# First full raw-Bass kernel: reflect-padded stencil residual, then block-wise masked softmax pooling over 2 × 2048 tokens on all five engines

A Trainium2 kernel in raw Bass, reviewed for correctness before it was run.

## The reference

~~~python
import numpy as np
import jax
import jax.numpy as jnp
def _softmax(x, axis=-1):
    return jax.nn.softmax(x, axis=axis)
def _gelu(x):
    return jax.nn.gelu(x, approximate=True)
def _silu(x):
    return jax.nn.silu(x)
def _sigmoid(x):
    return jax.nn.sigmoid(x)
def _layernorm(x, axis=-1, eps=1e-05):
    m = jnp.mean(x, axis=axis, keepdims=True)
    v = jnp.var(x, axis=axis, keepdims=True)
    return (x - m) / jnp.sqrt(v + eps)
def _scatter_add(tgt, idx, src, axis=0):
    return tgt.at[idx].add(src)
def _segment_sum(src, seg, n):
    return jax.ops.segment_sum(src, seg, n)
kernel_name = 'mk_cond_resid_d2_seqx_r2_80887e'
def setup_inputs(seed: int=0):
    np.random.seed(seed)
    _w = jnp.asarray
    def _rec_inputs():
        import jax
        import jax.numpy as jnp
        _rk = jax.random.key(seed)
        x = 0.5 + 0.2887 * jax.random.normal(jax.random.fold_in(_rk, 1), (2, 2048, 512), jnp.float32)
        _lenS = 2048 - jax.random.randint(jax.random.fold_in(_rk, 7), (2,), 0, max(1, 2048 // 4) + 1, jnp.int32)
        _lenS2 = 2048 - jax.random.randint(jax.random.fold_in(_rk, 8), (2,), 0, max(1, 2048 // 4) + 1, jnp.int32)
        condB_zX = jax.random.uniform(jax.random.fold_in(_rk, 11), (2,), jnp.float32, 0.0, 0.983423)
        condB_zY = jax.random.uniform(jax.random.fold_in(_rk, 12), (2,), jnp.float32, 0.0, 0.979075)
        condB_zR = jax.random.uniform(jax.random.fold_in(_rk, 13), (2,), jnp.float32, 0.0, 0.9968)
        itok_B_0_2 = jax.random.randint(jax.random.fold_in(_rk, 14), (2,), 0, 3, jnp.int32)
        return (x, condB_zX, condB_zY, condB_zR, itok_B_0_2)
    x, condB_zX, condB_zY, condB_zR, itok_B_0_2 = _rec_inputs()
    def _L0_cond_setup():
        import jax, jax.numpy as jnp
        import numpy as np
        key = jax.random.key(seed)
        k1, k2, k3, k4 = jax.random.split(key, 4)
        B, H, W = (64, 512, 512)
        return {'y': jax.random.uniform(k1, (B, H, W), dtype=jnp.float32), 'zX': jax.random.uniform(k2, (B, 1), dtype=jnp.float32), 'zY': jax.random.uniform(k3, (B, 1), dtype=jnp.float32), 'zR': jax.random.uniform(k4, (B, 1), dtype=jnp.float32), 'dx': 1, 'dy': 1}
    _L0_cond_all = _L0_cond_setup()
    _L0_cond_in = {k: v for k, v in _L0_cond_all.items() if k in ()}
    del _L0_cond_all
    def _L1_cond_setup():
        import jax, jax.numpy as jnp
        import numpy as np
        NEG_INF = -1e+30
        key = jax.random.key(seed)
        k1, k2, k3, k4, k5 = jax.random.split(key, 5)
        B, S, D, A = (16, 512, 512, 128)
        hidden = jax.random.normal(k1, (B, S, D), dtype=jnp.float32)
        W1 = jax.random.normal(k2, (D, A), dtype=jnp.float32) / np.sqrt(D)
        b1 = jax.random.normal(k3, (A,), dtype=jnp.float32) * 0.01
        v = jax.random.normal(k4, (A,), dtype=jnp.float32) / np.sqrt(A)
        prompt_type_ids = jax.random.randint(k5, (B,), 0, 3, dtype=jnp.int32)
        return {'hidden': hidden, 'W1': W1, 'b1': b1, 'v': v, 'prompt_type_ids': prompt_type_ids}
    _L1_cond_all = _L1_cond_setup()
    _L1_cond_in = {k: v for k, v in _L1_cond_all.items() if k in ('W1', 'b1', 'v')}
    del _L1_cond_all
    return {'x': x, 'condB_zX': condB_zX, 'condB_zY': condB_zY, 'condB_zR': condB_zR, 'itok_B_0_2': itok_B_0_2, 'L1_cond_W1': _L1_cond_in['W1'], 'L1_cond_b1': _L1_cond_in['b1'], 'L1_cond_v': _L1_cond_in['v']}
def reference(x, condB_zX, condB_zY, condB_zR, itok_B_0_2, L1_cond_W1, L1_cond_b1, L1_cond_v):
    import jax
    import jax.numpy as jnp
    def _L0_cond_ref(y, zX, zY, zR, dx, dy):
        import jax, jax.numpy as jnp
        import numpy as np
        yp_x = jnp.pad(y, ((0, 0), (0, 0), (1, 1)), mode='reflect')
        lap_x = (yp_x[:, :, :-2] - 2.0 * y + yp_x[:, :, 2:]) / (dx * dx)
        yp_y = jnp.pad(y, ((0, 0), (1, 1), (0, 0)), mode='reflect')
        lap_y = (yp_y[:, :-2, :] - 2.0 * y + yp_y[:, 2:, :]) / (dy * dy)
        du_dt = zX[:, :, None] * lap_x + zY[:, :, None] * lap_y + zR[:, :, None] * y * (1.0 - y)
        return du_dt
    def _L1_cond_ref(hidden, W1, b1, v, prompt_type_ids):
        import jax, jax.numpy as jnp
        import numpy as np
        NEG_INF = -1e+30
        B, S, D = hidden.shape
        attn_in = jnp.tanh(jnp.einsum('bsd,da->bsa', hidden, W1) + b1)
        scores = jnp.einsum('bsa,a->bs', attn_in, v)
        idx = jnp.arange(S)
        j = idx[:, None]
        l = idx[None, :]
        prefix_m = l <= j
        postfix_m = l >= j
        cloze_m = l != j
        pt = prompt_type_ids[:, None, None]
        mask = jnp.where(pt == 0, prefix_m[None], jnp.where(pt == 1, postfix_m[None], cloze_m[None]))
        masked_scores = jnp.where(mask, scores[:, None, :], NEG_INF)
        p = jax.nn.softmax(masked_scores, axis=-1)
        cnt = jnp.sum(mask, axis=-1).astype(hidden.dtype)
        pooled = jnp.einsum('bjl,bld->bjd', p, hidden) / cnt[..., None]
        return pooled
    x = x + _L0_cond_ref(x, condB_zX[:, None], condB_zY[:, None], condB_zR[:, None], 1, 1)
    x = x + _L1_cond_ref(x, L1_cond_W1, L1_cond_b1, L1_cond_v, itok_B_0_2)
    return x
_drawn_inputs = setup_inputs
def setup_inputs(seed=0):
    import zlib
    import numpy as np
    out = dict(_drawn_inputs(seed))
    spreads = {}
    factors = {}
    for name, (base, spread) in spreads.items():
        noise = np.random.default_rng([zlib.crc32(name.encode()), seed]).standard_normal(out[name].shape)
        drawn = base * np.exp(spread * noise) if base else spread * noise
        out[name] = jnp.asarray(drawn.astype(out[name].dtype))
    for name, factor in factors.items():
        out[name] = (out[name] * factor).astype(out[name].dtype)
    return out
~~~

## The kernel

A first version; none has passed the check yet.

The kernel computes x1 = x + stencil(x) tile by tile. PE applies a tridiagonal matmul with halo rows split into three bf16 pieces, Pool adds the left and right neighbours, ACT squares, and DVE combines. The attention scores follow from PE transposes, the W1 product and tanh. Each batch then runs a chain through one PSUM bank that forms block maxima, per-block weighted sums, row maxima and exponentials, so that a pooled row needs only its own block plus a 16-block summary. Hand-placed semaphores let batch 1's chain overlap batch 0's output.

~~~python
from contextlib import ExitStack
import concourse.bass as bass
from concourse import mybir
NB = 2
S = 2048
D = 512
A = 128
P = 128
NBLK = S // P
GB = 4
NGRP = NBLK // GB
TOT = NB * NBLK
DC = D // P
COPIES = P // NBLK
BIG = 1.0e30
CLAMP = 80.0
XS = 3
OS = 4
T_PART = {"hi": (0, 4, 6), "mid": (1, 5, 7), "lo": (2,)}
T_LAG = 2
W_LAG = 6
S_LAG = 8
CHAIN = 4 * (NGRP - 1) + S_LAG
B_LAG = 32
SLOTS = TOT + B_LAG
def build(nc, x, zX, zY, zR, itok, W1, b1, v, out):
    f32, bf16, i32 = mybir.dt.float32, mybir.dt.bfloat16, mybir.dt.int32
    ALU, ACT, AX = mybir.AluOpType, mybir.ActivationFunctionType, mybir.AxisListType
    ctx = ExitStack()
    with ctx:
        def sb(name, shape, dt=f32):
            return ctx.enter_context(nc.sbuf_tensor(name, shape, dt))
        def pb(name):
            return ctx.enter_context(nc.psum_tensor(name, [P, 512], f32))
        def sem(name):
            return ctx.enter_context(nc.semaphore(name))
        xin = sb("xin", [P, XS, GB, D + 2])
        x1 = sb("x1", [P, TOT, D])
        lr = sb("lr", [P, 2, GB, D])
        sq = sb("sq", [P, GB, D])
        x1T = sb("x1T", [P, 2, DC, GB * P])
        hT = sb("hT", [A, 2, GB * P])
        Pm = sb("Pm", [P, NB, NBLK, P])
        Wf = sb("Wf", [P, S])
        Wst = sb("Wst", [P, NB, S], bf16)
        Tf = sb("Tf", [P, D + 1])
        Th = sb("Th", [P, D + 1], bf16)
        Tm = sb("Tm", [P, D + 1], bf16)
        Tl = sb("Tl", [P, D + 1], bf16)
        Tst = sb("Tst", [P, NB, D + 2], bf16)
        TTr = sb("TTr", [P, DC, COPIES, NBLK])
        outs = sb("outs", [P, OS, D])
        halo = sb("halo", [96, NB, D])
        haloh = sb("haloh", [96, NB, D], bf16)
        halost = sb("halost", [96, NB, D], bf16)
        hsel = sb("hsel", [96, NBLK, P], bf16)
        ident = sb("ident", [P, P])
        offd = sb("offd", [P, P])
        tri = sb("tri", [P, NB, P])
        upper = sb("upper", [P, P])
        lower = sb("lower", [P, P])
        noteq = sb("noteq", [P, P])
        own = sb("own", [P, NB, P])
        W1s = sb("W1s", [P, DC, A])
        b1s = sb("b1s", [A, 1])
        vs = sb("vs", [A, 1])
        ones = sb("ones", [P, 1])
        one16 = sb("one16", [NBLK, P], bf16)
        eyeb = sb("eyeb", [NBLK, NBLK], bf16)
        repb = sb("repb", [NBLK, COPIES, NBLK], bf16)
        earlier = sb("earlier", [NBLK, NBLK], bf16)
        later = sb("later", [NBLK, NBLK], bf16)
        penF = sb("penF", [NBLK, NBLK])
        penB = sb("penB", [NBLK, NBLK])
        partrow = sb("partrow", [1, 3, P])
        part = sb("part", [P, 3])
        perm2 = sb("perm2", [P, 2, NBLK])
        permit = sb("permit", [P, NB, NBLK])
        permtmp = sb("permtmp", [P, NB, NBLK])
        posi = sb("posi", [P, NBLK], i32)
        pos = sb("pos", [P, NBLK])
        rpos = sb("rpos", [P, NBLK])
        cnt = sb("cnt", [P, NB, NBLK])
        z = sb("z", [P, 3, NB])
        ti = sb("ti", [P, NB], i32)
        tf = sb("tf", [P, NB])
        t = sb("t", [P, 3, NB])
        pen = sb("pen", [P, 3, NB])
        nt = sb("nt", [P, 2, NB])
        nzR = sb("nzR", [P, NB])
        cdia = sb("cdia", [P, NB])
        ssb = sb("ssb", [P, NB, NBLK])
        S16 = sb("S16", [NBLK, P])
        M16 = sb("M16", [NBLK, 1])
        Mb = sb("Mb", [NBLK, 1], bf16)
        Dm = sb("Dm", [NBLK, NBLK], bf16)
        Mr = sb("Mr", [P, NBLK + 1])
        earg = sb("earg", [P, NBLK])
        e = sb("e", [P, NBLK])
        erep = sb("erep", [P, COPIES, NBLK])
        RF = sb("RF", [NBLK, NBLK])
        RB = sb("RB", [NBLK, NBLK])
        Fb = sb("Fb", [NBLK, P + 1])
        Bb = sb("Bb", [NBLK, P + 1])
        m16 = sb("m16", [NBLK, P])
        mb = sb("mb", [NBLK, P], bf16)
        dc = sb("dc", [P, NB, NBLK])
        r = sb("r", [P, NB, NBLK])
        big = [pb(f"big{k}") for k in range(3)]
        tps = [pb(f"tps{k}") for k in range(2)]
        hps = pb("hps")
        sps = pb("sps")
        cps = pb("cps")
        s_x = [sem(f"s_x_slot{k}") for k in range(XS)]
        s_halo = sem("s_halo"); s_w1 = sem("s_w1"); s_small = sem("s_small")
        s_pool = sem("s_pool")
        s_pad = sem("s_pad"); s_lr = sem("s_lr"); s_sq = sem("s_sq")
        s_tri = sem("s_tri"); s_sel = sem("s_sel"); s_hst = sem("s_hst"); s_own = sem("s_own")
        s_cA = sem("s_cA"); s_cAp = sem("s_cAp")
        s_ps = sem("s_ps"); s_lin = sem("s_lin"); s_x1 = sem("s_x1")
        s_tp = sem("s_tp"); s_xT = sem("s_xT"); s_h = sem("s_h"); s_hT = sem("s_hT"); s_s = sem("s_s")
        s_dve = sem("s_dve")
        s_ssb = sem("s_ssb"); s_sT = sem("s_sT"); s_M = sem("s_M"); s_Mr = sem("s_Mr")
        s_ea = sem("s_ea"); s_e = sem("s_e"); s_er = sem("s_er"); s_TT = sem("s_TT")
        s_TTr = sem("s_TTr"); s_Trep = sem("s_Trep"); s_Tf = sem("s_Tf"); s_Tst = sem("s_Tst")
        s_m = sem("s_m"); s_mr = sem("s_mr"); s_mrc = sem("s_mrc")
        s_pa = sem("s_pa"); s_pe = sem("s_pe"); s_P = sem("s_P")
        s_wa = sem("s_wa"); s_we = sem("s_we"); s_wm = sem("s_wm"); s_W = sem("s_W")
        s_den = sem("s_den"); s_r = sem("s_r")
        s_psB = sem("s_psB"); s_o = sem("s_o"); s_st = [sem(f"s_store{k}") for k in range(OS)]
        block = ctx.enter_context(nc.Block())
        def ring_user(k):
            return big[k % 3]
        fills = []
        for i in range(SLOTS):
            if i < TOT:
                fills.append(("A", i))
            if i >= B_LAG:
                fills.append(("B", i - B_LAG))
        fill_of = {f: k for k, f in enumerate(fills)}
        def free_bank(pe, k):
            if k >= 3:
                kind, i = fills[k - 3]
                pe.wait_ge(s_lin if kind == "A" else s_o, i + 1)
        @block.sync
        def _(sp):
            for g in range(TOT // GB):
                if g >= XS:
                    sp.wait_ge(s_lr, g - XS + 1)
                    sp.wait_ge(s_sq, GB * (g - XS + 1))
                    sp.wait_ge(s_ps, GB * (g - XS + 1))
                n, q = divmod(g, NGRP)
                src = x[n, q * GB * P:(q + 1) * GB * P, :].rearrange("(k p) d -> p k d", p=P)
                sp.dma_start(xin[:, g % XS, :, 1:D + 1], src).then_inc(s_x[g % XS], 16)
                if g == 0:
                    sp.dma_start(W1s[:, :, :], W1.rearrange("(c p) a -> p c a", p=P)).then_inc(s_w1, 16)
            for j in range(TOT):
                n, q = divmod(j, NBLK)
                sp.wait_ge(s_o, j + 1)
                sp.dma_start(out[n, q * P:(q + 1) * P, :], outs[:, j % OS, :]).then_inc(s_st[j % OS], 16)
            for k in range(OS):
                sp.wait_ge(s_st[k], 16 * (TOT // OS))
        @block.scalar
        def _(act):
            for k, zz in enumerate((zX, zY, zR)):
                act.dma_start(z[:, k, :], zz.rearrange("(a n) -> a n", a=1).to_broadcast([P, NB])).then_inc(s_small, 16)
            act.dma_start(ti[:, :], itok.rearrange("(a n) -> a n", a=1).to_broadcast([P, NB])).then_inc(s_small, 16)
            for q in range(3):
                for n in range(NB):
                    base = 32 * q
                    act.dma_start(halo[base:base + 1, n, :], x[n, 1:2, :]).then_inc(s_halo, 16)
                    act.dma_start(halo[base + 1:base + 16, n, :], x[n, P - 1:S - 1:P, :]).then_inc(s_halo, 16)
                    act.dma_start(halo[base + 16:base + 31, n, :], x[n, P:S:P, :]).then_inc(s_halo, 16)
                    act.dma_start(halo[base + 31:base + 32, n, :], x[n, S - 2:S - 1, :]).then_inc(s_halo, 16)
            act.dma_start(b1s[:, :], b1.rearrange("(p a) -> p a", a=1)).then_inc(s_w1, 16)
            act.dma_start(vs[:, :], v.rearrange("(p a) -> p a", a=1)).then_inc(s_w1, 16)
            def square(i):
                g, k = divmod(i, GB)
                act.wait_ge(s_x[g % XS], 16 * (g // XS + 1))
                if i >= GB:
                    act.wait_ge(s_x1, i - GB + 1)
                nc.scalar.activation(sq[:, k, :], xin[:, g % XS, k, 1:D + 1], ACT.Square).then_inc(s_sq, 1)
            def evac_T(i):
                g = i // GB
                act.wait_ge(s_tp, i + 1)
                if g >= 2:
                    act.wait_ge(s_h, g - 1)
                nc.scalar.activation(x1T[:, g % 2, :, (i % GB) * P:(i % GB + 1) * P],
                                     tps[i % 2][:, :].rearrange("p (c t) -> p c t", c=DC), ACT.Copy).then_inc(s_xT, 1)
            def tanh(g):
                act.wait_ge(s_h, g + 1)
                if g >= 2:
                    act.wait_ge(s_s, g - 1)
                nc.scalar.activation(hT[:, g % 2, :], hps[:, :], ACT.Tanh, bias=b1s[:, 0:1]).then_inc(s_hT, 1)
            def exp_e(n):
                act.wait_ge(s_ea, n + 1)
                if n >= 1:
                    act.wait_ge(s_TT, n)
                nc.scalar.activation(e[:, :], earg[:, :], ACT.Exp).then_inc(s_e, 1)
            def evac_m(n, g):
                act.wait_ge(s_mr, NGRP * n + g + 1)
                if n >= 1:
                    act.wait_ge(s_W, n)
                nc.scalar.activation(Wf[:, g * 512:(g + 1) * 512], cps[:, :], ACT.Copy).then_inc(s_mrc, 1)
            def exp_P(n, g):
                act.wait_ge(s_pa, NBLK * n + GB * (g + 1))
                w = Pm[:, n, GB * g:GB * (g + 1), :]
                nc.scalar.activation(w, w, ACT.Exp, scale=-1.0).then_inc(s_pe, 1)
            def exp_W(n):
                act.wait_ge(s_wa, n + 1)
                nc.scalar.activation(Wf[:, :], Wf[:, :], ACT.Exp, scale=-1.0).then_inc(s_we, 1)
            act.wait_ge(s_w1, 48)
            square(0)
            square(1)
            for i in range(SLOTS):
                if i + 2 < TOT:
                    square(i + 2)
                if T_LAG <= i < TOT + T_LAG:
                    evac_T(i - T_LAG)
                g, k = divmod(i - W_LAG, GB)
                if k == 0 and 0 <= g < TOT // GB:
                    tanh(g)
                for n in range(NB):
                    c = i - CHAIN - NBLK * n
                    if c == 2:
                        exp_e(n)
                    if 5 <= c < 5 + NGRP:
                        evac_m(n, c - 5)
                    if 6 <= c < 6 + NGRP:
                        exp_P(n, c - 6)
                    if c == 5 + NGRP:
                        exp_W(n)
        @block.gpsimd
        def _(pool):
            seq = [0]
            def link(ins):
                seq[0] += 1
                ins.then_inc(s_pool, 1)
                pool.wait_ge(s_pool, seq[0])
            def select(tile, pattern, base, cm, op=ALU.not_equal, fill=1.0):
                link(pool.affine_select(out=tile, in_=tile, compare_op=op, fill=fill, base=base,
                                        pattern=pattern, channel_multiplier=cm))
            def pad_lr(g):
                pool.wait_ge(s_x[g % XS], 16 * (g // XS + 1))
                t_ = xin[:, g % XS]
                pool.tensor_copy(t_[:, :, 0:1], t_[:, :, 2:3]).then_inc(s_pad, 1)
                pool.tensor_copy(t_[:, :, D + 1:D + 2], t_[:, :, D - 1:D]).then_inc(s_pad, 1)
                pool.wait_ge(s_pad, 2 * (g + 1))
                if g >= 2:
                    pool.wait_ge(s_x1, GB * (g - 1))
                pool.tensor_tensor(lr[:, g % 2, :, :], t_[:, :, 0:D], t_[:, :, 2:D + 2], ALU.add).then_inc(s_lr, 1)
            link(pool.memset(ident[:, :], 0.0))
            select(ident[:, :], [[-1, P]], 0, 1)
            link(pool.memset(offd[:, :], 0.0))
            select(offd[:, :], [[-1, P]], 1, 1)
            pool.affine_select(out=offd[:, :], in_=offd[:, :], compare_op=ALU.not_equal, fill=1.0, base=-1,
                               pattern=[[-1, P]], channel_multiplier=1).then_inc(s_cA, 1)
            link(pool.memset(hsel[:, :, :], 0.0))
            for q in range(3):
                h = hsel[32 * q:32 * q + 32, :, :].rearrange("r b m -> r (b m)")
                select(h, [[-1, NBLK * P]], 0, P)
                select(h, [[-1, NBLK * P]], P - 1 - NBLK * P, P)
            pool.nop().then_inc(s_sel, 1)
            pad_lr(0)
            pad_lr(1)
            link(pool.memset(upper[:, :], 1.0))
            select(upper[:, :], [[1, P]], 0, -1, ALU.is_ge, 0.0)
            link(pool.memset(lower[:, :], 1.0))
            select(lower[:, :], [[-1, P]], 0, 1, ALU.is_ge, 0.0)
            link(pool.memset(noteq[:, :], 1.0))
            select(noteq[:, :], [[-1, P]], 0, 1, ALU.not_equal, 0.0)
            link(pool.memset(ones[:, :], 1.0))
            link(pool.memset(one16[:, :], 1.0))
            link(pool.memset(eyeb[:, :], 0.0))
            select(eyeb[:, :], [[-1, NBLK]], 0, 1)
            link(pool.memset(repb[:, :, :], 0.0))
            select(repb[:, :, :], [[0, COPIES], [-1, NBLK]], 0, 1)
            link(pool.memset(earlier[:, :], 1.0))
            select(earlier[:, :], [[1, NBLK]], 0, -1, ALU.is_gt, 0.0)
            link(pool.memset(later[:, :], 1.0))
            select(later[:, :], [[-1, NBLK]], 0, 1, ALU.is_gt, 0.0)
            link(pool.memset(penF[:, :], 0.0))
            select(penF[:, :], [[-1, NBLK]], 0, 1, ALU.is_gt, -BIG)
            link(pool.memset(penB[:, :], 0.0))
            select(penB[:, :], [[1, NBLK]], 0, -1, ALU.is_gt, -BIG)
            link(pool.memset(partrow[:, :, :], 0.0))
            for k, name in enumerate(("hi", "mid", "lo")):
                for c in T_PART[name]:
                    link(pool.memset(partrow[0:1, k, c * NBLK:(c + 1) * NBLK], 1.0))
            link(pool.iota(posi[:, :], pattern=[[P, NBLK]], base=1, channel_multiplier=1))
            link(pool.tensor_copy(pos[:, :], posi[:, :]))
            pool.tensor_scalar(rpos[:, :], pos[:, :], -1.0, float(S + 1), ALU.mult, ALU.add).then_inc(s_cAp, 1)
            def mask_P(n, g):
                pool.wait_ge(s_pe, NGRP * n + g + 1)
                if n == 0 and g == 0:
                    pool.wait_ge(s_own, 1)
                w = Pm[:, n, GB * g:GB * (g + 1), :]
                o = own[:, n:n + 1, :].to_broadcast([P, GB, P])
                pool.tensor_tensor(w, w, o, ALU.mult).then_inc(s_P, 1)
            def mask_W(n):
                pool.wait_ge(s_we, n + 1)
                w = Wf[:, :].rearrange("p (b j) -> p b j", b=NBLK)
                pm = permit[:, n, :].rearrange("p (b o) -> p b o", o=1).to_broadcast([P, NBLK, P])
                pool.tensor_tensor(w, w, pm, ALU.mult).then_inc(s_wm, 1)
            for i in range(SLOTS):
                if i % GB == 1 and i // GB + 2 < TOT // GB:
                    pad_lr(i // GB + 2)
                for n in range(NB):
                    c = i - CHAIN - NBLK * n
                    if 6 <= c < 6 + NGRP:
                        mask_P(n, c - 6)
                    if c == 5 + NGRP:
                        mask_W(n)
        @block.vector
        def _(dve):
            seq = [0]
            def link(ins):
                seq[0] += 1
                ins.then_inc(s_dve, 1)
                dve.wait_ge(s_dve, seq[0])
            vec = nc.vector
            dve.wait_ge(s_small, 64)
            link(vec.tensor_tensor(cdia[:, :], z[:, 0, :], z[:, 1, :], ALU.add))
            link(vec.scalar_tensor_tensor(out=cdia[:, :], in0=cdia[:, :], scalar=-2.0, in1=z[:, 2, :], op0=ALU.mult, op1=ALU.add))
            link(vec.tensor_scalar(cdia[:, :], cdia[:, :], 1.0, None, ALU.add))
            link(vec.tensor_scalar(nzR[:, :], z[:, 2, :], -1.0, None, ALU.mult))
            dve.wait_ge(s_cA, 1)
            for n in range(NB):
                link(vec.tensor_scalar(tri[:, n, :], ident[:, :], cdia[:, n:n + 1], None, ALU.mult))
                vec.scalar_tensor_tensor(out=tri[:, n, :], in0=offd[:, :], scalar=z[:, 1, n:n + 1], in1=tri[:, n, :],
                                         op0=ALU.mult, op1=ALU.add).then_inc(s_tri, 1)
            dve.wait_ge(s_halo, 16 * 24)
            for n in range(NB):
                link(vec.tensor_scalar(halo[:, n, :], halo[:, n, :], z[0:96, 1, n:n + 1], None, ALU.mult))
            link(vec.tensor_copy(haloh[:, :, :], halo[:, :, :]))
            vec.tensor_copy(halost[0:32, :, :], haloh[0:32, :, :]).then_inc(s_hst, 1)
            link(vec.tensor_tensor(halo[:, :, :], halo[:, :, :], haloh[:, :, :], ALU.subtract))
            link(vec.tensor_copy(haloh[:, :, :], halo[:, :, :]))
            vec.tensor_copy(halost[32:64, :, :], haloh[32:64, :, :]).then_inc(s_hst, 1)
            link(vec.tensor_tensor(halo[64:96, :, :], halo[64:96, :, :], haloh[64:96, :, :], ALU.subtract))
            vec.tensor_copy(halost[64:96, :, :], halo[64:96, :, :]).then_inc(s_hst, 1)
            def flags():
                link(vec.tensor_copy(tf[:, :], ti[:, :]))
                link(vec.tensor_scalar(t[:, 0, :], tf[:, :], 0.0, None, ALU.is_equal))
                link(vec.tensor_scalar(t[:, 1, :], tf[:, :], 1.0, None, ALU.is_equal))
                link(vec.tensor_tensor(t[:, 2, :], t[:, 0, :], t[:, 1, :], ALU.add))
                link(vec.tensor_scalar(t[:, 2, :], t[:, 2, :], -1.0, 1.0, ALU.mult, ALU.add))
                link(vec.tensor_scalar(pen[:, :, :], t[:, :, :], BIG, -BIG, ALU.mult, ALU.add))
                link(vec.tensor_scalar(nt[:, :, :], t[:, 0:2, :], -1.0, 1.0, ALU.mult, ALU.add))
                dve.wait_ge(s_cAp, 1)
                for n in range(NB):
                    link(vec.tensor_scalar(own[:, n, :], upper[:, :], t[:, 0, n:n + 1], None, ALU.mult))
                    link(vec.scalar_tensor_tensor(out=own[:, n, :], in0=lower[:, :], scalar=t[:, 1, n:n + 1], in1=own[:, n, :],
                                                  op0=ALU.mult, op1=ALU.add))
                    link(vec.scalar_tensor_tensor(out=own[:, n, :], in0=noteq[:, :], scalar=t[:, 2, n:n + 1], in1=own[:, n, :],
                                                  op0=ALU.mult, op1=ALU.add))
                    link(vec.tensor_scalar(cnt[:, n, :], pos[:, :], t[:, 0, n:n + 1], None, ALU.mult))
                    link(vec.scalar_tensor_tensor(out=cnt[:, n, :], in0=rpos[:, :], scalar=t[:, 1, n:n + 1], in1=cnt[:, n, :],
                                                  op0=ALU.mult, op1=ALU.add))
                    link(vec.tensor_scalar(permtmp[:, n, 0:1], t[:, 2, n:n + 1], float(S - 1), None, ALU.mult))
                    link(vec.tensor_scalar(cnt[:, n, :], cnt[:, n, :], permtmp[:, n, 0:1], None, ALU.add))
                dve.wait_ge(s_cA, 2)
                link(vec.tensor_copy(perm2[:, :, :], cps[:, 0:2 * NBLK].rearrange("p (a b) -> p a b", a=2)))
                link(vec.tensor_copy(part[:, :], cps[:, 2 * NBLK:2 * NBLK + 3]))
                for n in range(NB):
                    link(vec.tensor_scalar(permtmp[:, n, :], perm2[:, 0, :], nt[:, 1, n:n + 1], None, ALU.mult))
                    ins = vec.scalar_tensor_tensor(out=permit[:, n, :], in0=perm2[:, 1, :], scalar=nt[:, 0, n:n + 1],
                                                   in1=permtmp[:, n, :], op0=ALU.mult, op1=ALU.add)
                    link(ins)
                vec.tensor_copy(tf[:, :], ti[:, :]).then_inc(s_own, 1)
            def stencil(i):
                g, k = divmod(i, GB)
                n = i // NBLK
                dve.wait_ge(s_ps, i + 1)
                dve.wait_ge(s_lr, g + 1)
                vec.scalar_tensor_tensor(out=lr[:, g % 2, k, :], in0=lr[:, g % 2, k, :], scalar=z[:, 0, n:n + 1],
                                         in1=ring_user(fill_of["A", i])[:, :], op0=ALU.mult, op1=ALU.add).then_inc(s_lin, 1)
                dve.wait_ge(s_sq, i + 1)
                dve.wait_ge(s_lin, i + 1)
                vec.scalar_tensor_tensor(out=x1[:, i, :], in0=sq[:, k, :], scalar=nzR[:, n:n + 1],
                                         in1=lr[:, g % 2, k, :], op0=ALU.mult, op1=ALU.add).then_inc(s_x1, 1)
            def scores(n):
                dve.wait_ge(s_s, NGRP * (n + 1))
                vec.tensor_copy(ssb[:, n, :], sps[:, 0:NBLK]).then_inc(s_ssb, 1)
            def block_max(n):
                dve.wait_ge(s_sT, n + 1)
                link(vec.tensor_copy(S16[:, :], cps[0:NBLK, 0:P]))
                link(vec.tensor_reduce(M16[:, :], S16[:, :], AX.X, ALU.max))
                link(vec.tensor_copy(Mb[:, :], M16[:, :]))
                link(vec.tensor_copy(M16[:, :], Mb[:, :]))
                vec.tensor_scalar(Dm[:, :], eyeb[:, :], M16[:, 0:1], None, ALU.mult).then_inc(s_M, 1)
            def row_max(n):
                dve.wait_ge(s_Mr, n + 1)
                link(vec.tensor_copy(Mr[:, :], cps[:, 0:NBLK + 1]))
                vec.tensor_tensor(earg[:, :], ssb[:, n, :], Mr[:, 0:NBLK], ALU.subtract).then_inc(s_ea, 1)
                link(vec.tensor_tensor(RF[:, :], Mr[0:NBLK, 0:NBLK], penF[:, :], ALU.add))
                link(vec.tensor_reduce(Fb[:, 0:1], RF[:, :], AX.X, ALU.max))
                link(vec.tensor_tensor(RB[:, :], Mr[0:NBLK, 0:NBLK], penB[:, :], ALU.add))
                link(vec.tensor_reduce(Bb[:, P:P + 1], RB[:, :], AX.X, ALU.max))
                link(vec.tensor_tensor_scan(Fb[:, 1:P + 1], S16[:, :], S16[:, :], Fb[:, 0:1], ALU.max, ALU.max))
                link(vec.tensor_tensor_scan(Bb[:, 0:P][:, ::-1], S16[:, ::-1], S16[:, ::-1], Bb[:, P:P + 1], ALU.max, ALU.max))
                link(vec.tensor_scalar(m16[:, :], Fb[:, 1:P + 1], pen[0:NBLK, 0, n:n + 1], None, ALU.add))
                for src, k in ((Fb[:, 0:P], 2), (Bb[:, 0:P], 1), (Bb[:, 1:P + 1], 2)):
                    link(vec.scalar_tensor_tensor(out=m16[:, :], in0=src, scalar=pen[0:NBLK, k, n:n + 1], in1=m16[:, :],
                                                  op0=ALU.add, op1=ALU.max))
                vec.tensor_copy(mb[:, :], m16[:, :]).then_inc(s_m, 1)
            def spread_e(n):
                dve.wait_ge(s_e, n + 1)
                vec.tensor_copy(erep[:, :, :], e[:, :].rearrange("p (o b) -> p o b", o=1).to_broadcast([P, COPIES, NBLK])).then_inc(s_er, 1)
            def spread_T(n):
                dve.wait_ge(s_TT, n + 1)
                link(vec.tensor_copy(Tf[:, D:D + 1], cps[:, DC * NBLK:DC * NBLK + 1]))
                src = cps[:, 0:DC * NBLK].rearrange("p (c o b) -> p c o b", c=DC, o=1).to_broadcast([P, DC, COPIES, NBLK])
                vec.tensor_copy(TTr[:, :, :, :], src).then_inc(s_TTr, 1)
            def split_T(n):
                dve.wait_ge(s_Trep, n + 1)
                vec.tensor_copy(Tf[:, 0:D], cps[:, :]).then_inc(s_Tf, 1)
                dve.wait_ge(s_Tf, n + 1)
                link(vec.tensor_copy(Th[:, :], Tf[:, :]))
                link(vec.tensor_tensor(Tf[:, :], Tf[:, :], Th[:, :], ALU.subtract))
                link(vec.tensor_copy(Tm[:, :], Tf[:, :]))
                link(vec.tensor_tensor(Tf[:, :], Tf[:, :], Tm[:, :], ALU.subtract))
                link(vec.tensor_scalar(Tl[:, :], Tf[:, :], part[:, 2:3], None, ALU.mult))
                link(vec.scalar_tensor_tensor(out=Tl[:, :], in0=Tm[:, :], scalar=part[:, 1:2], in1=Tl[:, :], op0=ALU.mult, op1=ALU.add))
                vec.scalar_tensor_tensor(out=Tst[:, n, 0:D + 1], in0=Th[:, :], scalar=part[:, 0:1], in1=Tl[:, :],
                                         op0=ALU.mult, op1=ALU.add).then_inc(s_Tst, 1)
            def arg_P(n, g):
                dve.wait_ge(s_mrc, NGRP * n + g + 1)
                for b in range(GB * g, GB * (g + 1)):
                    vec.tensor_scalar(Pm[:, n, b, :], Wf[:, b * P:(b + 1) * P], ssb[:, n, b:b + 1], -CLAMP,
                                      ALU.subtract, ALU.max).then_inc(s_pa, 1)
            def arg_W(n):
                vec.tensor_scalar(Wf[:, :], Wf[:, :], Mr[:, NBLK:NBLK + 1], -CLAMP, ALU.subtract, ALU.max).then_inc(s_wa, 1)
            def split_W(n):
                dve.wait_ge(s_wm, n + 1)
                h = P // 2
                link(vec.tensor_copy(Wst[:, n, :], Wf[:, :]))
                link(vec.tensor_tensor(Wf[h:P, :], Wf[h:P, :], Wst[h:P, n, :], ALU.subtract))
                link(vec.tensor_copy(Wst[h:P, n, :], Wf[h:P, :]))
                q = 96
                vec.tensor_tensor(Wst[q:P, n, :], Wf[q:P, :], Wst[q:P, n, :], ALU.subtract).then_inc(s_W, 1)
            def norm(n):
                dve.wait_ge(s_den, n + 1)
                link(vec.tensor_tensor(dc[:, n, :], cps[:, 0:NBLK], cnt[:, n, :], ALU.mult))
                vec.reciprocal(r[:, n, :], dc[:, n, :]).then_inc(s_r, 1)
            def output(j):
                n, b = divmod(j, NBLK)
                dve.wait_ge(s_psB, j + 1)
                if b == 0:
                    dve.wait_ge(s_r, n + 1)
                if j >= OS:
                    dve.wait_ge(s_st[j % OS], 16 * (j // OS))
                vec.scalar_tensor_tensor(out=outs[:, j % OS, :], in0=ring_user(fill_of["B", j])[:, :], scalar=r[:, n, b:b + 1],
                                         in1=x1[:, j, :], op0=ALU.mult, op1=ALU.add).then_inc(s_o, 1)
            for i in range(SLOTS):
                if i < TOT:
                    stencil(i)
                if i == 3:
                    flags()
                if i >= B_LAG:
                    output(i - B_LAG)
                for n in range(NB):
                    c = i - CHAIN - NBLK * n
                    if c == 0:
                        scores(n)
                    if c == 1:
                        block_max(n)
                    if c == 2:
                        row_max(n)
                        spread_e(n)
                    if c == 3:
                        spread_T(n)
                    if c == 4:
                        split_T(n)
                    if 6 <= c < 6 + NGRP:
                        arg_P(n, c - 6)
                    if c == 5 + NGRP:
                        arg_W(n)
                        split_W(n)
                    if c == 11:
                        norm(n)
        @block.tensor
        def _(pe):
            mm = nc.tensor.matmul
            def tridiagonal(i):
                g, k = divmod(i, GB)
                n = i // NBLK
                ps = ring_user(fill_of["A", i])
                free_bank(pe, fill_of["A", i])
                pe.wait_ge(s_x[g % XS], 16 * (g // XS + 1))
                mm(ps[:, :], tri[:, n, :], xin[:, g % XS, k, 1:D + 1], start=True, stop=False)
                if i == 0:
                    pe.wait_ge(s_sel, 1)
                    pe.wait_ge(s_hst, 3)
                mm(ps[:, :], hsel[:, i % NBLK, :], halost[:, n, :], start=False, stop=True).then_inc(s_ps, 1)
            def transposes(i):
                pe.wait_ge(s_x1, i + 1)
                if i >= 2:
                    pe.wait_ge(s_xT, i - 1)
                for c in range(DC):
                    last = nc.tensor.transpose(tps[i % 2][:, c * P:(c + 1) * P], x1[:, i, c * P:(c + 1) * P], ident[:, :])
                last.then_inc(s_tp, 1)
            def w1_product(g):
                pe.wait_ge(s_xT, GB * (g + 1))
                if g >= 1:
                    pe.wait_ge(s_hT, g)
                if g == 0:
                    pe.wait_ge(s_w1, 48)
                for c in range(DC):
                    last = mm(hps[:, :], W1s[:, c, :], x1T[:, g % 2, c, :], start=(c == 0), stop=(c == DC - 1))
                last.then_inc(s_h, 1)
            def score(g):
                pe.wait_ge(s_hT, g + 1)
                if g % NGRP == 0 and g:
                    pe.wait_ge(s_ssb, g // NGRP)
                for k in range(GB):
                    b = (g % NGRP) * GB + k
                    last = mm(sps[:, b:b + 1], hT[:, g % 2, k * P:(k + 1) * P], vs[:, 0:1], start=True, stop=True)
                last.then_inc(s_s, 1)
            def chain(n, c):
                if c == 1:
                    pe.wait_ge(s_ssb, n + 1)
                    if n == 0:
                        pe.wait_ge(s_own, 1)
                    else:
                        pe.wait_ge(s_r, n)
                    nc.tensor.transpose(cps[0:NBLK, 0:P], ssb[:, n, :], ident[:, :]).then_inc(s_sT, 1)
                if c == 2:
                    pe.wait_ge(s_M, n + 1)
                    mm(cps[:, 0:NBLK], one16[:, :], Dm[:, :], start=True, stop=True)
                    mm(cps[:, NBLK:NBLK + 1], repb[:, :, :].rearrange("k c b -> k (c b)"), Mb[:, :], start=True, stop=True).then_inc(s_Mr, 1)
                if c == 3:
                    pe.wait_ge(s_er, n + 1)
                    pe.wait_ge(s_x1, NBLK * (n + 1))
                    for b in range(NBLK):
                        for k in range(DC):
                            mm(cps[:, k * NBLK + b:k * NBLK + b + 1], x1[:, n * NBLK + b, k * P:(k + 1) * P], e[:, b:b + 1],
                               start=True, stop=True)
                    mm(cps[:, DC * NBLK:DC * NBLK + 1], erep[:, :, :].rearrange("k c b -> k (c b)"), ones[:, :],
                       start=True, stop=True).then_inc(s_TT, 1)
                if c == 4:
                    pe.wait_ge(s_TTr, n + 1)
                    for k in range(DC):
                        last = nc.tensor.transpose(cps[:, k * P:(k + 1) * P], TTr[:, k, :, :].rearrange("p c b -> p (c b)"), ident[:, :])
                    last.then_inc(s_Trep, 1)
                if 5 <= c < 5 + NGRP:
                    g = c - 5
                    if g == 0:
                        pe.wait_ge(s_m, n + 1)
                        pe.wait_ge(s_Tf, n + 1)
                    else:
                        pe.wait_ge(s_mrc, NGRP * n + g)
                    for k in range(GB):
                        b = g * GB + k
                        last = mm(cps[:, k * P:(k + 1) * P], eyeb[:, b:b + 1].to_broadcast([NBLK, P]), mb[:, :],
                                  start=True, stop=True)
                    last.then_inc(s_mr, 1)
                if c == 11:
                    pe.wait_ge(s_mrc, NGRP * (n + 1))
                    pe.wait_ge(s_P, NGRP * (n + 1))
                    pe.wait_ge(s_Tst, n + 1)
                    pe.wait_ge(s_W, n + 1)
                    for b in range(NBLK):
                        mm(cps[:, b:b + 1], Pm[:, n, b, :], ones[:, :], start=True, stop=False)
                        last = mm(cps[:, b:b + 1], Wst[:, n, b * P:(b + 1) * P], Tst[:, n, D:D + 1], start=False, stop=True)
                    last.then_inc(s_den, 1)
            def pooled(j):
                n, b = divmod(j, NBLK)
                ps = ring_user(fill_of["B", j])
                free_bank(pe, fill_of["B", j])
                mm(ps[:, :], Pm[:, n, b, :], x1[:, j, :], start=True, stop=False)
                mm(ps[:, :], Wst[:, n, b * P:(b + 1) * P], Tst[:, n, 0:D], start=False, stop=True).then_inc(s_psB, 1)
            pe.wait_ge(s_tri, NB)
            for i in range(SLOTS):
                if i < TOT:
                    tridiagonal(i)
                if i >= B_LAG:
                    pooled(i - B_LAG)
                if T_LAG <= i < TOT + T_LAG:
                    transposes(i - T_LAG)
                if i == 3:
                    pe.wait_ge(s_cAp, 1)
                    rep = repb[:, :, :].rearrange("k c b -> k (c b)")
                    mm(cps[:, 0:NBLK], rep, earlier[:, :], start=True, stop=True)
                    mm(cps[:, NBLK:2 * NBLK], rep, later[:, :], start=True, stop=True)
                    for k in range(3):
                        last = mm(cps[:, 2 * NBLK + k:2 * NBLK + k + 1], partrow[0:1, k, :], ones[0:1, :], start=True, stop=True)
                    last.then_inc(s_cA, 1)
                g, k = divmod(i - W_LAG, GB)
                if k == 0 and 0 <= g < TOT // GB:
                    w1_product(g)
                g, k = divmod(i - S_LAG, GB)
                if k == 0 and 0 <= g < TOT // GB:
                    score(g)
                for n in range(NB):
                    chain(n, i - CHAIN - NBLK * n)
_INS = ["x", "condB_zX", "condB_zY", "condB_zR", "itok_B_0_2", "L1_cond_W1", "L1_cond_b1", "L1_cond_v"]
def kernel(**inputs):
    import numpy as np
    import concourse.bacc as bacc
    from concourse.bass_utils import run_bass_kernel_spmd
    nc = bacc.Bacc("TRN2", target_bir_lowering=False, num_devices=1)
    arrays, args = {}, []
    for name in _INS:
        a = np.ascontiguousarray(inputs[name])
        arrays[f"in_{name}"] = a
        args.append(nc.dram_tensor(f"in_{name}", a.shape, mybir.dt.from_np(a.dtype), kind="ExternalInput").ap())
    out = nc.dram_tensor("out", (NB, S, D), mybir.dt.float32, kind="ExternalOutput").ap()
    build(nc, *args, out)
    r = run_bass_kernel_spmd(nc, [arrays], core_ids=[0])
    return r.results[0]["out"]
~~~

## The check

The check is the build for the chip, then a run in the instruction-level simulator with its race detector on. The run must end, and the outputs must be finite and agree with the reference within bounds. The ways it can end:

A. it passes
B. a data race: two accesses to the same memory (SBUF, PSUM or DRAM) that nothing orders, a PSUM bank conflict among them
C. a semaphore race: a wait that different increments can meet, or an increment or clear that is not ordered with a wait and can change what the wait sees
D. deadlock or hang: instructions wait on each other for ever, whether the build finds the cycle, the simulator stops, or the run times out
E. NaN or inf turns up in an output or on the way
F. wrong values: finite, but they differ from the reference by more than the check allows
G. a read of memory that was never written or still holds another tile's data, or an access out of bounds
H. the build refuses the kernel: no space, an operand or instruction that the hardware rules do not allow, or a check of the builder such as low-precision accumulation
I. the chip stops the program with an error

## The review, before the run

**Space.** Eight `pb` tensors of 2 KiB fill the eight PSUM banks exactly. Summing every `sb` tensor gives 211,092 bytes per partition, or about 211.6 kB with each padded to 32 bytes. The Trainium skill's "SBUF — State Buffer" leaves about 208 KiB (212,992) after the descriptor scratch, so it fits with little over 1 kB to spare.

**`xin` slots.** Reuse waits on `s_lr`, `s_sq` and `s_ps` for group g-3, which covers Pool, ACT and PE. Each slot has its own semaphore with one load in flight. The pad columns 0 and D+1 lie outside the DMA's `1:D + 1`.

**`lr`, `sq`, `x1T`, `hT`.** The waits are `s_x1 >= GB*(g-1)`, `s_x1 >= i-GB+1`, `s_h >= g-1` and `s_s >= g-1`. Each matches the last reader of the buffer being overwritten.

**Ring banks.** `fills` is A0..A31, then B0..B31. Fill k uses bank k%3 and waits for fill k-3: B0 (k=32) waits for A29 through `s_lin >= 30`. Correct.

**`cps`, the shared bank.**
- Constants are read before `s_own`, and c=1 waits for it (`s_r` for n=1).
- c=2 waits `s_M`, after the `S16` copy. c=3 waits `s_er`, after the `Mr` copy.
- c=4 waits `s_TTr`. c=5 waits `s_Tf`. Later groups wait `s_mrc`. c=11 waits `NGRP * (n + 1)` of `s_mrc`.

Every PE write follows the previous DVE or ACT read.

**PSUM flags.** Each den column issues start, then accumulate, before the next column's start. The Trainium skill's "PSUM — Partial Sum Buffer" says a start clears bits, not data, so finished columns survive.

**Single-buffered chain tiles.** For n=1, `e` waits `s_TT`, `Wf` waits `s_W`, and `mb` is safe because `arg_P(0,3)` waited `s_mrc >= 4`. `ssb` is read back on DVE after the `s_ssb` → PE → `s_sT` round trip.

**Counts.** `s_halo` is 3·2·4·16 = 384, `s_w1` is 48 and `s_small` is 64; all are waited at their totals. `s_pa` rises 16 per batch and `s_P` 4. `s_cA` is raised by Pool and then PE, but PE first waits `s_tri`, which follows DVE's wait for 1. The two increments are therefore ordered.

**Deadlock.** Slots 20–31 and 36–47 were traced. For example, DVE slot 22 needs ACT's `exp_e`, which needs `s_ea`, which needs PE `chain(0,2)`, which needs DVE slot 21. Pool's `pad_lr(7)` sits at slot 21, before any `mask_P`. `split_W` waits only for Pool and ACT work in the same slot. No cycle was found.

**Same-engine order.** Dependent DVE reads are linked or pass through a semaphore. The exception is `arg_W`, which overwrites `Wf` right after `arg_P` reads it with no wait. That is write-after-read on an in-order engine. The Trainium skill's "VectorE: DVE Perf Modes" measures stale data only for read-after-write.

**Layouts.** The strided halo slices have 15 rows each, (2047-127)/128 and (2048-128)/128, so all 32 rows per piece are filled. `hsel` sets r=b at m=0 and r=16+b at m=127. `repb` maps p to p%16. The `T_PART` products hi·hi, hi·mid, hi·lo, mid·hi, mid·mid, lo·hi and lo·mid match `split_W`'s halves.

**Numerics.** `cdia` = 1 + zR − 2(zX+zY) is right. Clamping at −80 bounds exp at about 5.5e34 before the zero mask. The ±1e30 penalties stay finite. Prefix, postfix and cloze masks and counts match the reference. `Tst`'s last column is neither written nor read.

**Least trusted.** The reversed scan `Bb[:, 0:P][:, ::-1]` with `S16[:, ::-1]` needs negative-step access patterns from the builder. After it come the tight SBUF total, the unwaited `arg_W`, and `affine_select` on `hsel` at start partitions 32 and 64, which must count channels from the operand's start.

Chances: A 50, B 13, C 3, D 4, E 3, F 9, G 3, H 14, I 1.

Forecast: A

## The result

The version failed with a data race.

~~~text
RaceCondition: Single-core race (core 0)
WRITE(Wf) without proper synchronization with prior op READ(Wf) which is DVE instruction #148, but this WRITE is only synchronized with DVE instructions through #146.
Prior Instruction I-950 : DVE TensorScalarPtr wait:S[s_mrc]>=4 out=[dt.float32@Pm_set+1536:[[4096, 128], [1, 128]]] in=[dt.float32@Wf_set+1536:[[2048, 128], [1, 128]], dt.float32@ssb_set+12:[[32, 128], [1, 1]], -80] op0=AluOpType.subtract reverse0=False op1=AluOpType.max reverse1=False apply_transpose=False is_tensor_scalar_addr=False is_scalar_tensor_tensor=False is_tensor_tensor_scan=False negate_second_output=False  update:S[s_pa]++1
Current Instruction I-954 : DVE TensorScalarPtr out=[dt.float32@Wf_set:[[2048, 128], [1, 2048]]] in=[dt.float32@Wf_set:[[2048, 128], [1, 2048]], dt.float32@Mr_set+16:[[17, 128], [1, 1]], -80] op0=AluOpType.subtract reverse0=False op1=AluOpType.max reverse1=False apply_transpose=False is_tensor_scalar_addr=False is_scalar_tensor_tensor=False is_tensor_tensor_scan=False negate_second_output=False  update:S[s_wa]++1
~~~

## The repair

A later version passed the same check. Against the failing version:

~~~diff
--- before.py
+++ after.py
@@ -430,6 +430,7 @@
                     vec.tensor_scalar(Pm[:, n, b, :], Wf[:, b * P:(b + 1) * P], ssb[:, n, b:b + 1], -CLAMP,
                                       ALU.subtract, ALU.max).then_inc(s_pa, 1)
             def arg_W(n):
+                dve.wait_ge(s_pa, NBLK * (n + 1))
                 vec.tensor_scalar(Wf[:, :], Wf[:, :], Mr[:, NBLK:NBLK + 1], -CLAMP, ALU.subtract, ALU.max).then_inc(s_wa, 1)
             def split_W(n):
                 dve.wait_ge(s_wm, n + 1)
~~~

## Why

The fault is in `arg_W`, which starts its in-place update of `Wf` with no wait. The last four `arg_P` instructions, just ahead of it in the DVE queue, read `Wf`.

**Which instructions.** With `CHAIN` = 4·3 + 8 = 20, batch 0 reaches c = 9 in slot 29. There the DVE code runs `stencil(29)`, then `arg_P(0, 3)`, then `arg_W(0)`. The prior read has `Wf_set+1536`, and 1536 = 12·128. With `ssb_set+12` and `wait:S[s_mrc]>=4`, that is b = 12 of `arg_P(0, 3)`, its first instruction. The current one reads `Mr_set+16`, which is `Mr[:, NBLK:NBLK + 1]`, and covers all 2048 columns: `arg_W(0)`. I-950 to I-954 leaves room for b = 12 to 15 and then `arg_W`.

**Why #146 and #148.** Count the DVE compute instructions in code order from 1:
- The setup before the slot loop has 17 and `flags` has 28, making 45.
- Stencils 0 to 28 add 58, making 103.
- Batch 0's chain adds `scores` 1, `block_max` 5, `row_max` 13, `spread_e` 1, `spread_T` 2, `split_T` 8 and twelve of `arg_P`. That is 42, making 145.
- `stencil(29)` is #146 (the `s_lin` increment) and #147 (the `s_x1` increment).
- b = 12 is #148, b = 15 is #151, and `arg_W(0)` is #152.

Inside `stencil(29)`, `dve.wait_ge(s_lin, i + 1)` waits for #146. That proves completion through #146, the number in the message. The next wait, `s_mrc>=4` from ACT, adds nothing later. The reads of blocks 0 to 11 are at or before #145 and so are covered by accident. Blocks 12 to 15 are not, and #148 is the first of them.

The increments on `s_pa` do not help by themselves. ACT waits for them in `exp_P`, but nothing DVE waits on before `arg_W` follows `exp_P(n, 3)`, whose wait is the one that covers the last four reads. `split_W` waits on `s_wm` only afterwards.

**The repair.** It is the single line `dve.wait_ge(s_pa, NBLK * (n + 1))`. Only `arg_P` raises `s_pa`, 16 times per batch, so the waits are for 16 and then 32. Neither value can be reached until all sixteen reads of that batch have completed, which makes this a real ordering. It cannot block: every increment it needs comes from an instruction earlier in the same queue, whose own `s_mrc` wait has already been met. The diff has no other line, and the later version passed.

Batch 1 has the same gap in slot 45, where no stencil runs to give a chance `s_lin` wait. The failing run stopped at batch 0, so a report there is not run, but the repair covers it. The evidence does not settle whether the unordered write would ever have changed a value.

## On a chip

Damage is unlikely but not excluded. The VectorE page that the review cites gives two-port fp32 `tensor_scalar` a second stream starting half-way, at column 1024; `arg_W`, started after the reads, would then reach column 1536 only 512 elements later. That is an inference: the page measures stale data for read-after-write without a wait, and nothing shown measures this write-after-read.

## The review in hindsight

The review found the exact place and then excused it: "The exception is `arg_W`, which overwrites `Wf` right after `arg_P` reads it with no wait. That is write-after-read on an in-order engine." It listed the place among the least trusted, gave B 13 and forecast A.

The unchecked assumption was that issue order on one engine counts as ordering for a write after a read. Its support was a page that reports a measured hazard for the opposite direction. A measurement of one hazard says nothing about whether the other needs a wait. The check also names a race detector, so the question was whether any wait proves the reads complete, not whether stale data is likely.

The code gave the answer before any run. `arg_P` already raises `s_pa`, and no DVE line waits on it. Taking the DVE wait that proves the latest DVE work complete, `dve.wait_ge(s_lin, i + 1)` in `stencil(29)`, and counting forward to `arg_W` shows four reads of `Wf` after it. The kernel's habit of passing dependent DVE steps through `link` also marked this pair as an omission.

## What to carry to other kernels

In hand-synchronised code, treat a write after a read on the same engine as needing a completion wait or an explicit drain; this race detector reported it here, where neither covered the read. For each in-place update, find the latest instruction on that engine that the waits so far prove complete, and list every access to the buffer after that instruction. A semaphore that the readers raise orders nothing for an engine that waits on it neither itself nor through another engine's wait, and an unrelated wait may cover only some of the reads.
